# A change to a kernel

A Trainium2 kernel in Tile. Each change is traced through the code before it is run; then its result is given, and at the end why.

## The inputs

From the reference program:

~~~python
kernel_name = 'mk_macaron_d1_jaxref_r8_12f43a'
~~~

The reference program's inputs, by name, type and shape:

~~~text
L0_attn_x: float32 [8, 1024, 128]
L0_attn_w_q: float32 [128, 128]
L0_attn_w_k: float32 [128, 128]
L0_attn_w_v: float32 [128, 128]
L0_ffn_input_ids: int32 [2, 64]
L0_ffn_gate_w: float32 [16, 128]
L0_ffn_gate_b: float32 [16]
L0_ffn_w13: float32 [16, 128, 128]
L0_ffn_w2: float32 [16, 128, 64]
L0_ffn_w13_s: float32 [128, 128]
L0_ffn_w2_s: float32 [128, 64]
~~~

## The kernel

This version passes the check below. Parts that the changes do not touch are left out, as marked.

~~~python
import math
from contextlib import ExitStack
# ... lines 3 to 11 stand in the diff
PSUM = bass.MemoryType.PSUM
P = 128
TOPK = 4
ROUTE_SCALE = 2.5
LN_EPS = 1e-5
TAKEN = 3.0e38
PAD = -3.0e38
MASKED = -1.0e30
@with_exitstack
def kernel_body(
    ctx: ExitStack,
    tc: tile.TileContext,
    x: bass.AP,
    w_qkv: bass.AP,
    gate_w: bass.AP,
    gate_b: bass.AP,
    w_gate: bass.AP,
    w_up: bass.AP,
    w_sh: bass.AP,
# ... lines 31 to 36 stand in the diff
    B, S, D = x.shape
    E = gate_w.shape[1]
    I = w_sh_down.shape[0]
    NT = S // P
    GT = 4
    NG = NT // GT
    W = GT * P
    EI = E * I
    NP = EI // P
    SCALE = 1.0 / math.sqrt(D)
# ... lines 47 to 54 stand in the diff
    dram = ctx.enter_context(tc.tile_pool(name="dram", bufs=3, space=bass.MemoryType.DRAM))
    ps_all = ctx.enter_context(tc.tile_pool(name="ps_all", bufs=1, space=PSUM))
    psum = ps_all.tile([P, 8 * W], F32, name="psum")
    def bank(i, n=1):
        return psum[:, i * W : (i + n) * W]
    held = {n: set() for n in range(8)}
    by_age = [6, 7, 1, 2, 3, 4, 5]
    now = [-1]
    def other_bank():
        for n in by_age:
            free = not held[n] & {now[0] - 1, now[0], now[0] + 1} and now[0] >= 0
            if n > 5 or free:
                by_age.remove(n)
                by_age.append(n)
                return bank(n)
    def tiles_of(ap):
        return ap.rearrange("p (j q) -> p j q", q=P)
    ident = const.tile([P, P], F32, name="ident")
    make_identity(nc, ident)
    causal = const.tile([P, P], F32, name="causal")
    make_causal_mask(nc, causal, MASKED)
# ... lines 76 to 85 stand in the diff
        if g == 0:
            xs[b] = xpool.tile([P, NT, D], F32, tag="x", name=f"x{b}")
        tiles = slice(g * GT, (g + 1) * GT)
        nc.sync.dma_start(
            out=xs[b][:, tiles, :], in_=x[b].rearrange("(t p) d -> p t d", p=P)[:, tiles, :]
        )
    load_x(0, 0)
    SW = P // GT
    gw = const.tile([P, SW], F32, name="gw")
    nc.vector.memset(gw[:, E:], 0.0)
    nc.scalar.dma_start(out=gw[:, :E], in_=gate_w)
    gb = const.tile([P, E], F32, name="gb")
    nc.scalar.dma_start(out=gb, in_=gate_b.broadcast_to([P, E]))
    ws = const.tile([P, 2 * I], F32, name="ws")
# ... lines 100 to 102 left out
    for n in range(2):
        cols = slice(n * EI // 2, (n + 1) * EI // 2)
# ... lines 105 to 108 left out
    wd = const.tile([P, NP, D], F32, name="wd")
    nc.sync.dma_start(out=wd, in_=w_down.rearrange("(n p) d -> p n d", p=P))
    wsd = const.tile([P, 2, D], F32, name="wsd")
    for n in range(2):
        rows = slice(n * I, (n + 1) * I)
        nc.vector.memset(wsd[rows, 1 - n, :], 0.0)
        nc.sync.dma_start(out=wsd[rows, n, :], in_=w_sh_down)
    wqkv = const.tile([P, 3, D], F32, name="wqkv")
    cs = const.tile([P, 2, S], F32, name="cs")
    for n in range(19):
        nc.tensor.matmul(bank(2)[:, :P], ident, ident, start=True, stop=True)
    def stats(key, b, tiles):
# ... lines 121 to 137 stand in the diff
                xn[:, j, :], xs[b][:, t, :], mvs[key][:, t, 0:1], rstd[:, j : j + 1],
                ALU.subtract, ALU.mult,
            )
        return xn
    def transposed(key, g, xn, hT):
        pt = other_bank()
        for j in range(GT):
# ... lines 145 to 150 stand in the diff
            self.key = f"f{layer}_{b}"
        def norm_a(self):
            self.rstd = deviation(self.key, self.g)
        def norm_b(self):
            self.xn = normed(self.key, self.b, self.g, self.rstd)
        def turn(self):
            self.hT = ln.tile([P, W], F32, tag="hT", name=f"hT_{self.nm}")
            transposed(self.key, self.g, self.xn, self.hT)
        def route_a(self):
            lt = other_bank()[:, :P]
            for j in range(GT):
                nc.tensor.matmul(
# ... lines 163 to 169 stand in the diff
            nc.tensor.transpose(self.lg, self.lt, ident)
        def score(self):
            self.sc = small.tile([P, GT, E], F32, tag="sc", name=f"sc_{self.nm}")
            lg = self.lg.rearrange("p (j e) -> p j e", e=SW)[:, :, :E]
            nc.scalar.activation(self.sc, lg, AF.Exp, scale=-1.0)
# ... lines 175 to 181 stand in the diff
            self.m8 = small.tile([P, GT, 8], F32, tag="m8", name=f"m8_{self.nm}")
            for j in range(GT):
                nc.vector.max(self.m8[:, j, :], self.bi[:, j, :E])
            nc.vector.memset(self.m8[:, :, TOPK:], PAD)
        def top_b(self):
            self.rp = small.tile([P, GT, E + TOPK], F32, tag="rp", name=f"rp_{self.nm}")
            for j in range(GT):
                nc.vector.match_replace(
                    self.rp[:, j, :], self.m8[:, j, :], self.bi[:, j, :], TAKEN
                )
        def top_c(self):
# ... lines 193 to 199 stand in the diff
            nc.vector.scalar_tensor_tensor(
# ... lines 201 to 222 stand in the diff
            nc.tensor.matmul(
                bank(2 * (k % 2) + 1), wg[:, units], self.hT, start=True, stop=True
# ... lines 225 to 231 stand in the diff
            if self.n > 0 or k > 0:
                self.gate(k)
            nc.tensor.matmul(u_ps, wu[:, units], self.hT, start=True, stop=True)
            sg = work.tile([P, W], F32, tag="sg", name=f"sg_{nm}")
            nc.scalar.activation(sg, g_ps, AF.Silu)
            hid = self.hidT[:, k, :]
# ... lines 238 to 244 stand in the diff
            for j in tiles:
                nc.tensor.matmul(
                    self.y_of(j), self.hidT[:, k, j * P : (j + 1) * P], wd[:, k, :],
                    start=(k == 0 and self.n == 0 and j == tiles[0]),
                    stop=(k == NP - 1 and j == tiles[-1]),
                )
        def down_shared(self, tiles=range(GT)):
            for j in tiles:
                nc.tensor.matmul(
                    self.y_of(j), self.sh[:, j * P : (j + 1) * P], wsd[:, self.n % 2, :],
                    start=(self.n > 0 and j == tiles[0]), stop=False,
                )
        def add(self, tiles=range(GT), queue=nc.sync):
            n = 0 if tiles[0] == 0 else 1
            y = tiles_of(bank(n))[:, tiles[0] : tiles[-1] + 1, :]
            ts = slice(self.g * GT + tiles[0], self.g * GT + tiles[-1] + 1)
            xg = xs[self.b][:, ts, :]
            nc.vector.scalar_tensor_tensor(xg, y, 0.5, xg, ALU.mult, ALU.add)
            if self.layer == 1:
                queue.dma_start(
                    out=out[self.b].rearrange("(t p) d -> p t d", p=P)[:, ts, :], in_=xg
                )
    class Shared:
        def __init__(self, pair):
            self.pair = pair
# ... lines 270 to 284 stand in the diff
        def deviations(self):
            self.rstd = [deviation(self.key, g) for g in range(NG)]
            b = self.b
# ... lines 288 to 294 stand in the diff
            self.xn[g] = normed(self.key, self.b, g, self.rstd[g])
        def turn(self, g):
            transposed(self.key, g, self.xn[g], self.hT[:, g * W : (g + 1) * W])
        def project(self, w, g):
# ... lines 299 to 308 stand in the diff
            nc.gpsimd.tensor_tensor(other, other, cs[:, 1, cols], ALU.mult)
            nc.gpsimd.tensor_tensor(r[:, cols], r[:, cols], other, ALU.add)
        def values(self, g):
            pv = tiles_of(other_bank())
            for j in range(GT):
                t = g * GT + j
                nc.tensor.matmul(
                    pv[:, j, :], self.hT[:, t * P : (t + 1) * P], wqkv[:, 2, :],
                    start=True, stop=True,
                )
            nc.scalar.copy(self.v[:, g * GT : (g + 1) * GT, :], pv)
    class Query:
        def __init__(self, heads, i):
            self.h, self.i, self.b = heads, i, heads.b
            self.nm = f"{heads.b}_{i}"
        def scores(self, first):
            h, i = self.h, self.i
            width = self.width = (i + 1) * P
            s = self.s = bank(first, 2)
            for c in range(0, width, W):
                e = min(c + W, width)
                nc.tensor.matmul(
                    s[:, c:e], h.q[:, i * P : width], h.k[:, c:e], start=True, stop=True
# ... lines 332 to 342 stand in the diff
            )
        def turn(self, half):
            if half == 0:
                self.prT = att.tile([P, NT, P], F32, tag="prT", name=f"prT_{self.nm}")
                rl = self.h.rl[:, self.i : self.i + 1]
                nc.vector.reciprocal(rl, rl)
            k = half * GT
            n = min(GT, self.i + 1 - k)
            if n <= 0:
                return
            tp = tiles_of(other_bank())
            for j in range(n):
                nc.tensor.transpose(
                    tp[:, j, :], self.pr[:, (k + j) * P : (k + j + 1) * P], ident
                )
            if half == 0:
                nc.scalar.copy(self.prT[:, k : k + n, :], tp[:, :n, :])
            else:
                nc.vector.tensor_copy(self.prT[:, k : k + n, :], tp[:, :n, :])
        def attend(self):
            i = self.i
            o = other_bank()[:, :D]
            for j in range(i + 1):
                nc.tensor.matmul(
                    o, self.prT[:, j, :], self.h.v[:, j, :], start=(j == 0), stop=(j == i)
                )
            xt = xs[self.b][:, i, :]
            nc.vector.scalar_tensor_tensor(
# ... lines 371 to 392 stand in the diff
    hold((1,), (NPER - 1, "D0"), (NPER - 1, "D8"))
    for p in range(NPER):
        hold((0,), (p, "U1"), (p, "D8"))
# ... lines 396 to 455 stand in the diff
        if gr.layer == 1:
            for t in range(gr.g * GT, (gr.g + 1) * GT):
                assert done[gr.b, t] < when(p - 2, "U5")
        if p % 2 == 0:
            pair = Shared(groups[p : p + 2])
# ... lines 461 to 481 stand in the diff
    at(0, "D6", lambda: stats("f0_1", 1, range(GT, NT)))
    def load_attention():
        nc.sync.dma_start(out=wqkv, in_=w_qkv)
        nc.sync.dma_start(out=cs, in_=rope)
    def run(p, slot):
        now[0] = when(p, slot)
        for f in jobs.pop((p, slot), []):
            f()
    gr = groups[0]
    stats("f0_0", 0, range(GT))
    gr.norm_a()
    gr.norm_b()
    gr.turn()
    gr.route_a()
    gr.gate(0)
    gr.route_b()
    gr.score()
    gr.top_a()
# ... lines 500 to 506 stand in the diff
    for p, gr in enumerate(groups):
        run(p, "U0")
        for k in range(NP):
            gr.up(k)
            if p == 0 and k < 2:
                run(p, f"U{k + 1}")
                if k == 1:
                    gr.weigh(k)
            else:
                gr.weigh(k)
                run(p, f"U{k + 1}")
# ... lines 518 to 533 left out
        for slot in slots:
# ... lines 535 to 548 left out
):
# ... lines 550 to 552 left out
    x = np.asarray(L0_attn_x)
    B, S, D = x.shape
    E, I2, _ = L0_ffn_w13.shape
    I = I2 // 2
    def transposed(w):
        return np.ascontiguousarray(np.asarray(w).T)
    def halves(w):
        w = np.asarray(w)
        return np.concatenate([w[0::2], w[1::2]], axis=0)
    w_qkv = np.stack(
        [transposed(halves(L0_attn_w_q)), transposed(halves(L0_attn_w_k)), transposed(L0_attn_w_v)],
# ... lines 564 to 569 stand in the diff
    cos, sin = np.cos(angle), np.sin(angle)
    rope = np.stack(
        [np.concatenate([cos, cos], axis=0), np.concatenate([sin, -sin], axis=0)], axis=1
    )
    arrays = {
        "x": x,
        "w_qkv": w_qkv,
        "gate_w": transposed(L0_ffn_gate_w),
        "gate_b": np.asarray(L0_ffn_gate_b).reshape(1, E),
        "w_gate": transposed(w13[:, :I].reshape(E * I, D)),
        "w_up": transposed(w13[:, I:].reshape(E * I, D)),
        "w_sh": transposed(L0_ffn_w13_s),
# ... lines 582 to 587 stand in the diff
    args = [
        nc.dram_tensor(name, a.shape, mybir.dt.from_np(a.dtype), kind="ExternalInput").ap()
        for name, a in arrays.items()
    ]
    args.append(nc.dram_tensor("out_x", x.shape, F32, kind="ExternalOutput").ap())
    with tile.TileContext(nc) as tc:
        kernel_body(tc, *args)
    r = run_bass_kernel_spmd(nc, [arrays], core_ids=[0])
    return r.results[0]["out_x"]
~~~

## The check

Each version is built for the chip and then run in the instruction-level simulator with its race detector on. The run must end, and the outputs must be finite and agree with the reference within bounds. A version can fail by a data race, a semaphore race, a deadlock, NaN or inf, wrong values, a read of memory that it has not written, or a refusal by the build. The simulator fills memory that was never written with NaN and refuses most reads of bytes that still belong to an earlier tile. Tile gives a tile its slot at its first write; tiles of one tag take their slots in the order in which the code first writes them, while other ready work may be reordered; a deadlock over slots is found when the kernel is built. The race detector takes semaphore waits and drains, with what follows from them, as order. Queue order serves between TensorE's matmuls and transposes, except in the row-tile case below; on another engine it does not order a compute instruction's write after an earlier compute instruction's read, whatever the distance. It also counts as data races, when nothing orders them, two engines on one PSUM bank and 32-partition quadrant, reads included; two matmuls from different row tiles of one tiling mode into one bank and quadrant; and two Pool instructions in which different Q7 cores both read or both write the same 16 partitions, the cores being counted from each operand's start partition. A wait on an engine's compute instruction covers its earlier compute instructions. Most reads of SBUF or PSUM bytes last written under another tensor's name are refused, padding included.

## Change 1, to the kernel above

~~~diff
--- before.py
+++ after.py
@@ -3,9 +3,11 @@
 import concourse.bass as bass
 import concourse.tile as tile
 from concourse import mybir
-from concourse.masks import make_causal_mask, make_identity
+from concourse.ap import dram_disjoint_views
+from concourse.masks import make_causal_mask, make_identity, make_upper_triangular
 from concourse._compat import with_exitstack
 F32 = mybir.dt.float32
+I32 = mybir.dt.int32
 AF = mybir.ActivationFunctionType
 ALU = mybir.AluOpType
 AX = mybir.AxisListType
@@ -31,6 +33,7 @@
     w_down: bass.AP,
     w_sh_down: bass.AP,
     rope: bass.AP,
+    w_table: bass.AP,
     out: bass.AP,
 ):
     nc = tc.nc
@@ -47,8 +50,10 @@
     assert D == P and 2 * I == P and NG == 2 and B == 8
     const = ctx.enter_context(tc.tile_pool(name="const", bufs=1))
     xpool = ctx.enter_context(tc.tile_pool(name="xpool", bufs=5))
+    sort = ctx.enter_context(tc.tile_pool(name="sort", bufs=2))
+    store = ctx.enter_context(tc.tile_pool(name="store", bufs=1, space=bass.MemoryType.DRAM))
     ln = ctx.enter_context(tc.tile_pool(name="ln", bufs=2))
-    small = ctx.enter_context(tc.tile_pool(name="small", bufs=3))
+    small = ctx.enter_context(tc.tile_pool(name="small", bufs=2))
     work = ctx.enter_context(tc.tile_pool(name="work", bufs=3))
     big = ctx.enter_context(tc.tile_pool(name="big", bufs=2))
     att = ctx.enter_context(tc.tile_pool(name="att", bufs=2))
@@ -76,10 +81,34 @@
     neg_half = const.tile([P, GT], F32, name="neg_half")
     nc.gpsimd.memset(neg_half, -0.5)
     biased = []
-    for n in range(2):
+    for n in range(4):
         bi = const.tile([P, GT, E + TOPK], F32, name=f"biased{n}")
         nc.gpsimd.memset(bi[:, :, E:], PAD)
         biased.append(bi)
+    tri = const.tile([P, P], F32, name="tri")
+    make_upper_triangular(nc, tri, 1.0, diag=False)
+    ones = const.tile([P, P], F32, name="ones")
+    nc.gpsimd.memset(ones, 1.0)
+    CB = 2
+    CT = CB * NT
+    NS = CT * TOPK + E
+    counts_i = const.tile([P, CT], I32, name="counts_i")
+    nc.gpsimd.iota(counts_i, pattern=[[P, CT]], base=0, channel_multiplier=0)
+    number_i = const.tile([P, 1], I32, name="number_i")
+    nc.gpsimd.iota(number_i, pattern=[[0, 1]], base=0, channel_multiplier=1)
+    counts = const.tile([P, CT], F32, name="counts")
+    nc.gpsimd.tensor_copy(counts, counts_i)
+    number = const.tile([P, 1], F32, name="number")
+    nc.gpsimd.tensor_copy(number, number_i)
+    LEAD = 8
+    sums = []
+    for n in range(2):
+        sm = const.tile([P, LEAD + CT, E], F32, name=f"sums{n}")
+        nc.gpsimd.memset(sm[:, :LEAD, :], 0.0)
+        es = const.tile([P, LEAD + E], F32, name=f"esums{n}")
+        nc.gpsimd.memset(es[:, :LEAD], 0.0)
+        sums.append((sm, es))
+    zeros = sums[0][0][:, :LEAD, :].rearrange("p t e -> p (t e)")
     ctx.enter_context(tc.manual_schedule())
     xs, mvs = [None] * B, {}
     def load_x(b, g):
@@ -121,17 +150,17 @@
         if key not in mvs:
             mvs[key] = small.tile([P, NT, 2], F32, tag="mv", name=f"mv_{key}", bufs=16)
         for t in tiles:
-            st = small.tile([P, 6], F32, tag="st", name=f"st_{key}_{t}")
+            st = small.tile([P, 6], F32, tag="st", name=f"st_{key}_{t}", bufs=3)
             nc.vector.bn_stats(st, xs[b][:, t, :])
             nc.vector.bn_aggr(mvs[key][:, t, :], st)
     def deviation(key, g):
         tiles = slice(g * GT, (g + 1) * GT)
-        rstd = small.tile([P, GT], F32, tag="rstd", name=f"rs_{key}_{g}")
+        rstd = small.tile([P, GT], F32, tag="rstd", name=f"rs_{key}_{g}", bufs=6)
         nc.vector.tensor_scalar(rstd, mvs[key][:, tiles, 1], LN_EPS, None, ALU.add)
         nc.gpsimd.tensor_tensor(rstd, rstd, neg_half, ALU.pow)
         return rstd
-    def normed(key, b, g, rstd):
-        xn = ln.tile([P, GT, D], F32, tag=f"xn{key[0]}", name=f"xn_{key}_{g}")
+    def normed(key, b, g, rstd, tag="xn", bufs=3):
+        xn = ln.tile([P, GT, D], F32, tag=tag, name=f"xn_{key}_{g}", bufs=bufs)
         for j in range(GT):
             t = g * GT + j
             nc.vector.tensor_scalar(
@@ -145,6 +174,7 @@
             nc.tensor.transpose(tiles_of(pt)[:, j, :], xn[:, j, :], ident)
         nc.scalar.copy(hT, pt)
     class Group:
+        chunk = None
         def __init__(self, layer, b, g, n):
             self.layer, self.b, self.g, self.n = layer, b, g, n
             self.nm = f"{layer}_{b}_{g}"
@@ -163,7 +193,7 @@
                     lt[j * SW : (j + 1) * SW, :], gw, self.hT[:, j * P : (j + 1) * P],
                     start=True, stop=True, tile_position=(0, j * SW),
                 )
-            self.lt = small.tile([P, P], F32, tag="lt", name=f"lt_{self.nm}", bufs=2)
+            self.lt = small.tile([P, P], F32, tag="lt", name=f"lt_{self.nm}", bufs=1)
             nc.scalar.copy(self.lt, lt)
         def route_b(self):
             self.lg = other_bank()[:, :P]
@@ -175,7 +205,7 @@
         def top_a(self):
             nc.vector.tensor_scalar(self.sc, self.sc, 1.0, None, ALU.add)
             nc.vector.reciprocal(self.sc, self.sc)
-            self.bi = biased[self.n % 2]
+            self.bi = biased[self.n % 2 + (2 if self.chunk else 0)]
             nc.vector.tensor_tensor(
                 self.bi[:, :, :E], self.sc, gb.unsqueeze(1).broadcast_to([P, GT, E]), ALU.add
             )
@@ -193,7 +223,7 @@
             sel = small.tile([P, GT, E], F32, tag="sel", name=f"sel_{self.nm}")
             nc.vector.tensor_tensor(sel, self.rp[:, :, :E], self.bi[:, :, :E], ALU.not_equal)
             nc.vector.tensor_tensor(sel, sel, self.sc, ALU.mult)
-            tot = small.tile([P, GT], F32, tag="tot", name=f"tot_{self.nm}")
+            tot = small.tile([P, GT], F32, tag="tot", name=f"tot_{self.nm}", bufs=3)
             nc.vector.tensor_reduce(tot, sel, AX.X, ALU.add)
             nc.vector.reciprocal(tot, tot)
             self.comb = small.tile([P, E, GT], F32, tag="comb", name=f"comb_{self.nm}")
@@ -201,22 +231,27 @@
                 self.comb.rearrange("p e t -> p t e"), sel, ROUTE_SCALE,
                 tot.unsqueeze(2).broadcast_to([P, GT, E]), ALU.mult, ALU.mult,
             )
-        def spread(self, parts=2):
+        def spread(self):
             n = E * GT
             ct = other_bank()[:, :P]
             nc.tensor.transpose(ct[:n, :], self.comb.rearrange("p e t -> p (e t)"), ident)
-            cT = small.tile([P, P], F32, tag="cT", name=f"cT_{self.nm}", bufs=2)
+            cT = small.tile([P, P], F32, tag="cT", name=f"cT_{self.nm}", bufs=1)
             nc.scalar.copy(cT[:n, :], ct[:n, :])
             cd = dram.tile([E, W], F32, tag="cd", name=f"cd_{self.nm}")
             nc.sync.dma_start(out=cd.rearrange("e (t p) -> (e t) p", p=P), in_=cT[:n, :])
-            pairs = cd.rearrange("(n h) s -> h n s", h=2)
-            self.cb = big.tile([P, NP, W], F32, tag="cb", name=f"cb_{self.nm}")
+            self.pairs = cd.rearrange("(n h) s -> h n s", h=2)
+            self.cb = [None] * 2
+        def load_weights(self, half, parts=1):
+            N = NP // 2
+            cb = big.tile([P, N, W], F32, tag="cb", name=f"cb_{self.nm}_{half}")
+            self.cb[half] = cb
             for q in range(parts):
-                ns = slice(q * NP // parts, (q + 1) * NP // parts)
+                ns = slice(q * N // parts, (q + 1) * N // parts)
+                src = slice(half * N + ns.start, half * N + ns.stop)
                 for h in range(2):
                     nc.sync.dma_start(
-                        out=self.cb[h * I : (h + 1) * I, ns, :],
-                        in_=pairs[h, ns, :].unsqueeze(0).broadcast_to([I, NP // parts, W]),
+                        out=cb[h * I : (h + 1) * I, ns, :],
+                        in_=self.pairs[h, src, :].unsqueeze(0).broadcast_to([I, N // parts, W]),
                     )
         def gate(self, k):
             units = slice(k * P, (k + 1) * P)
@@ -225,7 +260,7 @@
             )
         def up(self, k):
             if k == 0:
-                self.hidT = big.tile([P, NP, W], F32, tag="hidT", name=f"hidT_{self.nm}")
+                self.hidT = big.tile([P, NP, W], F32, tag="hidT", name=f"hidT_{self.nm}", bufs=1)
             nm = f"{self.nm}_{k}"
             units = slice(k * P, (k + 1) * P)
             g_ps, u_ps = bank(2 * (k % 2) + 1), bank(2 * (k % 2))
@@ -238,7 +273,9 @@
             nc.vector.tensor_tensor(hid, u_ps, sg, ALU.mult)
         def weigh(self, k):
             hid = self.hidT[:, k, :]
-            nc.gpsimd.tensor_tensor(hid, hid, self.cb[:, k, :], ALU.mult)
+            cb = self.cb[2 * k // NP][:, k % (NP // 2), :]
+            engine = nc.vector if self.n >= NPER - 4 and k % 2 else nc.gpsimd
+            engine.tensor_tensor(hid, hid, cb, ALU.mult)
         def y_of(self, j):
             return bank(0 if self.n < NPER - 1 or j < GT // 2 else 1)[:, j * P : (j + 1) * P]
         def down(self, k, tiles=range(GT)):
@@ -270,15 +307,243 @@
         def up(self):
             self.h = work.tile([P, W], F32, tag="sh", name=f"sh_{self.pair[0].nm}", bufs=1)
             for n, gr in enumerate(self.pair):
-                nc.tensor.matmul(bank(5 - n), ws, gr.hT, start=True, stop=True)
-            for n, gr in enumerate(self.pair):
-                s_ps = bank(5 - n)
+                s_ps = other_bank()
+                nc.tensor.matmul(s_ps, ws, gr.hT, start=True, stop=True)
                 ss = work.tile([P, W], F32, tag="sg", name=f"ss_{gr.nm}")
                 nc.scalar.activation(ss[I:, :], s_ps[:I, :], AF.Silu)
                 nc.vector.tensor_tensor(
                     self.h[n * I : (n + 1) * I, :], s_ps[I:, :], ss[I:, :], ALU.mult
                 )
                 gr.sh = self.h
+    class SortedGroup(Group):
+        def __init__(self, layer, b, g, n, chunk):
+            super().__init__(layer, b, g, n)
+            self.chunk = chunk
+            self.tiles = slice(n * GT, (n + 1) * GT)
+            self.got = {}
+        def norm_b(self):
+            self.xn = normed(self.key, self.b, self.g, self.rstd, "xnc", CB * NG + 2)
+        def turn(self):
+            self.hT = ln.tile([P, W], F32, tag="hTs", name=f"hT_{self.nm}", bufs=3)
+            transposed(self.key, self.g, self.xn, self.hT)
+        def top_c(self):
+            chosen = self.chunk.chosen[:, self.tiles, :]
+            nc.vector.tensor_tensor(chosen, self.rp[:, :, :E], self.bi[:, :, :E], ALU.not_equal)
+            sel = small.tile([P, GT, E], F32, tag="sel", name=f"sel_{self.nm}")
+            nc.vector.tensor_tensor(sel, chosen, self.sc, ALU.mult)
+            tot = small.tile([P, GT], F32, tag="tot", name=f"tot_{self.nm}", bufs=3)
+            nc.vector.tensor_reduce(tot, sel, AX.X, ALU.add)
+            nc.vector.reciprocal(tot, tot)
+            nc.vector.scalar_tensor_tensor(
+                self.chunk.comb[:, self.tiles, :], sel, 0.5 * ROUTE_SCALE,
+                tot.unsqueeze(2).broadcast_to([P, GT, E]), ALU.mult, ALU.mult,
+            )
+        def shared_up(self):
+            p = other_bank()
+            nc.tensor.matmul(p, ws, self.hT, start=True, stop=True)
+            ss = work.tile([P, W], F32, tag="sg", name=f"ss_{self.nm}")
+            nc.scalar.activation(ss[I:, :], p[:I, :], AF.Silu)
+            self.h = work.tile([P, W], F32, tag="hs", name=f"sh_{self.nm}", bufs=2)
+            nc.vector.tensor_tensor(self.h[:I, :], p[I:, :], ss[I:, :], ALU.mult)
+        def shared(self):
+            y = other_bank()
+            for j in range(GT):
+                cols = slice(j * P, (j + 1) * P)
+                nc.tensor.matmul(
+                    y[:, cols], self.h[:I, cols], wsd[:I, 0, :], start=True, stop=True
+                )
+            tiles = slice(self.g * GT, (self.g + 1) * GT)
+            xg = xs[self.b][:, tiles, :]
+            nc.vector.scalar_tensor_tensor(xg, tiles_of(y), 0.5, xg, ALU.mult, ALU.add)
+            self.kept = dram.tile([P, GT, D], F32, tag="kept", name=f"kept_{self.nm}", bufs=8)
+            nc.sync.dma_start(out=self.kept, in_=xg)
+        def fetch(self):
+            self.x = sort.tile([P, GT, D], F32, tag="xr", name=f"xr_{self.nm}", bufs=1)
+            nc.sync.dma_start(out=self.x, in_=self.kept)
+        def gather(self, j, k):
+            if k == 0:
+                self.got[j] = sort.tile([P, TOPK, D], F32, tag="got", name=f"got_{self.nm}_{j}")
+            t = self.n * GT + j
+            nc.gpsimd.indirect_dma_start(
+                out=self.got[j][:, k, :], out_offset=None, in_=self.chunk.results,
+                in_offset=bass.IndirectOffsetOnAxis(ap=self.chunk.place[:, t, k : k + 1], axis=0),
+            )
+        def gathered(self, j):
+            t = self.n * GT + j
+            xt = self.x[:, j, :]
+            for k in range(TOPK):
+                nc.vector.scalar_tensor_tensor(
+                    xt, self.got[j][:, k, :], self.chunk.weight[:, t, k : k + 1], xt,
+                    ALU.mult, ALU.add,
+                )
+            if j == GT - 1:
+                tiles = slice(self.g * GT, (self.g + 1) * GT)
+                nc.sync.dma_start(
+                    out=out[self.b].rearrange("(t p) d -> p t d", p=P)[:, tiles, :], in_=self.x
+                )
+    class Chunk:
+        def __init__(self, n, layer, batches):
+            self.n = n
+            self.groups = [
+                SortedGroup(layer, b, g, NG * m + g, self)
+                for m, b in enumerate(batches) for g in range(NG)
+            ]
+            self.rows = store.tile([NS * P, D], F32, name=f"rows{n}")
+            self.views = dram_disjoint_views(self.rows, CT * TOPK)
+            self.results = store.tile([NS * P, D], F32, name=f"results{n}")
+        def clear(self, part, parts):
+            n = NS * P // parts
+            nc.sync.dma_start(
+                out=self.rows[part * n : (part + 1) * n, :].rearrange("(p a) d -> p a d", p=P),
+                in_=zeros.unsqueeze(1).broadcast_to([P, n // P, D]),
+            )
+        def begin(self):
+            n = self.n
+            self.chosen = sort.tile([P, CT, E], F32, tag="chosen", name=f"chosen{n}", bufs=1)
+            self.comb = sort.tile([P, CT, E], F32, tag="combc", name=f"combc{n}", bufs=1)
+        def sums_of(self, k, steps, first):
+            for m, d in enumerate(steps):
+                a, b = sums[m % 2][k], sums[(m + 1) % 2][k]
+                n = a.shape[1] - LEAD
+                nc.vector.tensor_tensor(
+                    b[:, LEAD:], a[:, LEAD:], a[:, LEAD - d : LEAD - d + n], ALU.add
+                )
+            return sums[len(steps) % 2][k]
+        def count(self):
+            flat = self.chosen.rearrange("p t e -> p (t e)")
+            pk = other_bank()
+            n = CT * E
+            nc.tensor.matmul(pk[:, :n], ones, flat, start=True, stop=True)
+            nc.tensor.matmul(pk[:, n : 2 * n], tri, flat, start=True, stop=True)
+            nc.vector.tensor_copy(
+                sums[0][0][:, LEAD:, :], pk[:, :n].rearrange("p (t e) -> p t e", e=E)
+            )
+            at = self.at = sort.tile([P, CT, E], F32, tag="at", name=f"at{self.n}", bufs=1)
+            run_ = self.sums_of(0, (1, 2, 4, 8), None)
+            nc.vector.tensor_tensor(
+                at, pk[:, n : 2 * n].rearrange("p (t e) -> p t e", e=E),
+                run_[:, LEAD - 1 : LEAD - 1 + CT, :], ALU.add,
+            )
+            tot = run_[:, LEAD + CT - 1, :]
+            above = work.tile([P, E, CT], F32, tag="sg", name=f"above{self.n}")
+            nc.vector.tensor_tensor(
+                above, tot.unsqueeze(2).broadcast_to([P, E, CT]),
+                counts.unsqueeze(1).broadcast_to([P, E, CT]), ALU.is_gt,
+            )
+            nc.vector.tensor_reduce(sums[0][1][:, LEAD:], above, AX.X, ALU.add)
+            ends = self.ends = self.sums_of(1, (1, 2, 4, 8), None)
+            base = small.tile([P, E], F32, tag="base", name=f"base{self.n}", bufs=1)
+            nc.vector.tensor_scalar(
+                base, ends[:, LEAD - 1 : LEAD - 1 + E], float(P), 1.0, ALU.mult, ALU.add
+            )
+            upto = small.tile([P, E], F32, tag="upto", name=f"upto{self.n}", bufs=1)
+            nc.vector.tensor_scalar(upto, ends[:, LEAD:], number, None, ALU.is_le)
+            owner = small.tile([P, 1], F32, tag="owner", name=f"owner{self.n}", bufs=1)
+            nc.vector.tensor_reduce(owner, upto, AX.X, ALU.add)
+            self.owners = small.tile([P, SW], F32, tag="owners", name=f"ows{self.n}", bufs=1)
+            nc.vector.tensor_scalar(
+                self.owners, owner.broadcast_to([P, SW]), E - 1.0, None, ALU.min
+            )
+            nc.vector.tensor_tensor(
+                at, at, base.unsqueeze(1).broadcast_to([P, CT, E]), ALU.add
+            )
+            nc.vector.tensor_tensor(at, at, self.chosen, ALU.mult)
+        def places(self):
+            self.top = sort.tile([P, CT, 8], F32, tag="top8", name=f"top8_{self.n}")
+            for t in range(CT):
+                nc.vector.max(self.top[:, t, :], self.at[:, t, :])
+            self.place = sort.tile([P, CT, TOPK], I32, tag="place", name=f"place{self.n}")
+            nc.vector.tensor_scalar(
+                self.place, self.top[:, :, :TOPK], -1.0, None, ALU.add
+            )
+            op = other_bank()[:SW, :P]
+            nc.tensor.matmul(op, self.owners, ident, start=True, stop=True)
+            self.owner = sort.tile([1, P], I32, tag="owner", name=f"owner_i{self.n}")
+            nc.vector.tensor_scalar(self.owner, op[:1, :], float(D), None, ALU.mult)
+        def weights(self, m):
+            if m == 0:
+                self.weight = sort.tile([P, CT, TOPK], F32, tag="wk", name=f"wk{self.n}")
+            tiles = slice(m * GT, (m + 1) * GT)
+            eq = work.tile([P, GT, TOPK, E], F32, tag="sg", name=f"eq{self.n}_{m}")
+            shape = [P, GT, TOPK, E]
+            nc.vector.tensor_tensor(
+                eq, self.at[:, tiles, :].unsqueeze(2).broadcast_to(shape),
+                self.top[:, tiles, :TOPK].unsqueeze(3).broadcast_to(shape), ALU.is_equal,
+            )
+            nc.vector.tensor_tensor(
+                eq, eq, self.comb[:, tiles, :].unsqueeze(2).broadcast_to(shape), ALU.mult
+            )
+            nc.vector.tensor_reduce(self.weight[:, tiles, :], eq, AX.X, ALU.add)
+        def scatter(self, t, k):
+            nc.gpsimd.indirect_dma_start(
+                out=self.views[t * TOPK + k],
+                out_offset=bass.IndirectOffsetOnAxis(ap=self.place[:, t, k : k + 1], axis=0),
+                in_=self.groups[t // GT].xn[:, t % GT, :], in_offset=None,
+            )
+    class Rows:
+        def __init__(self, chunk, i):
+            self.chunk, self.i, self.nm = chunk, i, f"{chunk.n}_{i}"
+        def load(self):
+            self.x, self.w = [], []
+            for h in range(2):
+                q = 2 * self.i + h
+                x = sort.tile([P, GT, D], F32, tag="xs", name=f"xs{self.nm}_{h}")
+                nc.sync.dma_start(
+                    out=x,
+                    in_=self.chunk.rows[q * W : (q + 1) * W, :].rearrange("(t p) d -> p t d", p=P),
+                )
+                w = sort.tile([P, GT, 2 * D], F32, tag="wt", name=f"wt{self.nm}_{h}", bufs=4)
+                _, rows = nc.values_load_multi_w_load_instructions(
+                    self.chunk.owner[0:1, q * GT : (q + 1) * GT], engines=[mybir.EngineType.SP],
+                    min_val=0, max_val=(E - 1) * D,
+                    skip_runtime_bounds_check_because="the owner is held below the number of experts",
+                )
+                for j, row in enumerate(rows):
+                    nc.sync.dma_start(out=w[:, j, :], in_=w_table[bass.ds(row, D), :])
+                self.x.append(x)
+                self.w.append(w)
+        def turn(self):
+            self.hT = []
+            for h in range(2):
+                hT = ln.tile([P, W], F32, tag="hTs", name=f"hTs{self.nm}_{h}", bufs=3)
+                pt = other_bank()
+                for j in range(GT):
+                    nc.tensor.transpose(tiles_of(pt)[:, j, :], self.x[h][:, j, :], ident)
+                (nc.scalar.copy, nc.vector.tensor_copy)[h](hT, pt)
+                self.hT.append(hT)
+        def up(self):
+            self.h = work.tile([P, W], F32, tag="hs", name=f"hs{self.nm}", bufs=2)
+            for h in range(2):
+                p = other_bank()
+                for j in range(GT):
+                    cols = slice(j * P, (j + 1) * P)
+                    nc.tensor.matmul(
+                        p[:, cols], self.w[h][:, j, :D], self.hT[h][:, cols], start=True, stop=True
+                    )
+                ss = work.tile([P, W], F32, tag="sg", name=f"sq{self.nm}_{h}")
+                nc.scalar.activation(ss[I:, :], p[:I, :], AF.Silu)
+                nc.vector.tensor_tensor(
+                    self.h[h * I : (h + 1) * I, :], p[I:, :], ss[I:, :], ALU.mult
+                )
+        def down(self):
+            ps = [other_bank(), other_bank()]
+            for j in range(GT):
+                for h in range(2):
+                    rows, cols = slice(h * I, (h + 1) * I), slice(j * P, (j + 1) * P)
+                    nc.tensor.matmul(
+                        ps[h][:, cols], self.h[rows, cols], self.w[h][rows, j, D:],
+                        start=True, stop=True, tile_position=(h * I, 0),
+                    )
+            for h in range(2):
+                q = 2 * self.i + h
+                y = sort.tile([P, GT, D], F32, tag="ysb", name=f"ysb{self.nm}_{h}", bufs=2)
+                (nc.scalar.copy, nc.vector.tensor_copy)[h](y, tiles_of(ps[h]))
+                nc.sync.dma_start(
+                    out=self.chunk.results[q * W : (q + 1) * W, :].rearrange(
+                        "(t p) d -> p t d", p=P
+                    ),
+                    in_=y,
+                )
     class Heads:
         def __init__(self, b):
             self.b, self.key = b, f"a{b}"
@@ -288,7 +553,7 @@
             self.q = att.tile([P, S], F32, tag="q", name=f"q_{b}")
             self.k = att.tile([P, S], F32, tag="k", name=f"k_{b}")
             self.v = att.tile([P, NT, D], F32, tag="v", name=f"v_{b}")
-            self.rl = small.tile([P, NT], F32, tag="rl", name=f"rl_{b}")
+            self.rl = small.tile([P, NT], F32, tag="rl", name=f"rl_{b}", bufs=3)
             self.hT = ln.tile([P, S], F32, tag="hTa", name=f"hT_{self.key}", bufs=1)
             self.xn = [None] * NG
         def norm(self, g):
@@ -299,10 +564,10 @@
             nm = f"{'qk'[w]}_{self.b}_{g}"
             r = (self.q, self.k)[w]
             cols = slice(g * W, (g + 1) * W)
-            p = bank(5 - w)
+            p = other_bank()
             nc.tensor.matmul(p, wqkv[:, w, :], self.hT[:, cols], start=True, stop=True)
             H = D // 2
-            other = work.tile([P, W], F32, tag="ot", name=f"o_{nm}", bufs=2)
+            other = work.tile([P, W], F32, tag="sg", name=f"o_{nm}")
             nc.scalar.copy(other[:H, :], p[H:, :])
             nc.scalar.copy(other[H:, :], p[:H, :])
             nc.vector.tensor_tensor(r[:, cols], p, cs[:, 0, cols], ALU.mult)
@@ -332,11 +597,11 @@
                 )
             diag = s[:, i * P : width]
             nc.vector.tensor_tensor(diag, diag, causal, ALU.add)
-            top = self.top = small.tile([P, 1], F32, tag="top", name=f"top_{self.nm}")
+            top = self.top = small.tile([P, 1], F32, tag="top", name=f"top_{self.nm}", bufs=4)
             nc.vector.tensor_reduce(top, s[:, :width], AX.X, ALU.max)
             nc.vector.tensor_scalar(top, top, -SCALE, None, ALU.mult)
         def exp(self):
-            self.pr = att.tile([P, S], F32, tag="pr", name=f"pr_{self.nm}", bufs=3)
+            self.pr = att.tile([P, S], F32, tag="pr", name=f"pr_{self.nm}")
             nc.scalar.activation(
                 self.pr[:, : self.width], self.s[:, : self.width], AF.Exp, bias=self.top,
                 scale=SCALE, accum_out=self.h.rl[:, self.i : self.i + 1],
@@ -371,22 +636,24 @@
                 xt, o, self.h.rl[:, i : i + 1], xt, ALU.mult, ALU.add
             )
             stats(f"f1_{self.b}", self.b, [i])
-    LAG = 4
-    order = [(0, b) for b in range(LAG)]
-    for b in range(LAG, B):
-        order += [(1, b - LAG), (0, b)]
-    order += [(1, b) for b in range(B - LAG, B)]
+    SCATTER = (58, 50)
+    GATHER = ((18 * 16 + 11, 50), (18 * 19 + 8, 58))
+    SORTED = 2 * CB
+    order = [(0, b) for b in range(B)] + [(1, b) for b in range(SORTED, B)]
     NPER = NG * len(order)
     groups = [
         Group(layer, b, g, 2 * n + g) for n, (layer, b) in enumerate(order) for g in range(NG)
     ]
     heads = [Heads(b) for b in range(B)]
+    chunks = [Chunk(n, 1, range(n * CB, (n + 1) * CB)) for n in range(SORTED // CB)]
     jobs = {}
     def at(p, slot, *fs):
         jobs.setdefault((p, slot), []).extend(fs)
     slots = [f"U{k}" for k in range(NP + 1)] + [f"D{k}" for k in range(NP + 1)]
     def when(p, slot):
         return p * len(slots) + slots.index(slot)
+    def place_of(n):
+        return n // len(slots), slots[n % len(slots)]
     def hold(banks, first, last):
         for n in banks:
             held[n] |= set(range(when(*first), when(*last) + 1))
@@ -396,60 +663,49 @@
         hold((1,), (p, "U1"), (p, "U8"))
         hold((2, 3), (p, "U1"), (p, "D1"))
     turn_of = {(gr.layer, gr.b, gr.g): p for p, gr in enumerate(groups)}
-    queue = [(b, i) for b in range(B) for i in range(NT)]
     starts, done = {}, {}
-    for p in range(3, 29):
-        for n in range(2 if p in (15, 21) or (p % 2 == 0 and p != 26) else 3):
-            if not queue:
-                continue
-            b, i = queue.pop(0)
-            starts.setdefault(b, p)
-            q = Query(heads[b], i)
-            s, first, e, t0, t1, a = (
-                ((p, "U7"), 4, (p, "D0"), (p, "D3"), (p, "D5"), (p, "D7")),
-                ((p, "D2"), 2, (p, "D5"), (p, "D8"), (p + 1, "U0"), (p + 1, "U2")),
-                ((p, "D4"), 4, (p, "D7"), (p + 1, "U3"), (p + 1, "U4"), (p + 1, "U5")),
-            )[n]
-            at(*s, lambda q=q, first=first: q.scores(first))
-            hold((first, first + 1), s, e)
-            at(*e, q.exp)
-            at(*t0, lambda q=q: q.turn(0))
-            at(*t1, lambda q=q: q.turn(1))
-            at(*a, q.attend)
-            done[b, i] = when(*a)
-    assert not queue
+    for n in range(B * NT):
+        b, i, p = n // NT, n % NT, 3 + n // 4
+        starts.setdefault(b, p)
+        q = Query(heads[b], i)
+        s, first, e, t0, t1, a = (
+            ((p, "U2"), 4, (p, "U4"), (p, "U6"), (p, "U7"), (p, "D0")),
+            ((p, "U6"), 4, (p, "U8"), (p, "D2"), (p, "D3"), (p, "D5")),
+            ((p, "D2"), 2, (p, "D4"), (p, "D7"), (p, "D8"), (p + 1, "U1")),
+            ((p, "D5"), 4, (p, "D7"), (p + 1, "U2"), (p + 1, "U3"), (p + 1, "U5")),
+        )[n % 4]
+        at(*s, lambda q=q, first=first: q.scores(first))
+        hold((first, first + 1), s, e)
+        at(*e, q.exp)
+        at(*t0, lambda q=q: q.turn(0))
+        at(*t1, lambda q=q: q.turn(1))
+        at(*a, q.attend)
+        done[b, i] = when(*a)
     for b in range(B):
         h, st = heads[b], starts[b]
-        ready = when(turn_of[0, b, 1] + 1, "U7")
-        if b == 0:
-            p0, p1 = st - 1, st - 1
-            places = ("U8", "D0", "D2", "D3", "D5", "D6", "D7", "D8")
-        else:
-            p0, p1 = st - 2, st - 1
-            places = ("D0", "D3", "D5", "D8", "U1", "U4", "U5", "U6")
-        assert ready < when(p0, places[0])
-        at(p0, places[0], h.deviations)
-        at(p0, places[1], lambda h=h: h.norm(0))
-        at(p0, places[2], lambda h=h: h.norm(1))
-        at(p0, places[3], lambda h=h: h.turn(0))
-        at(p1, places[4], lambda h=h: h.turn(1))
+        p = st - 1
+        assert when(turn_of[0, b, 1] + 1, "U7") < when(p, "U8")
+        at(p, "U8", h.deviations)
+        at(p, "D0", lambda h=h: h.norm(0))
+        at(p, "D2", lambda h=h: h.norm(1))
+        at(p, "D3", lambda h=h: h.turn(0))
+        at(p, "D5", lambda h=h: h.turn(1))
         for w in range(2):
-            for p, slot, g in ((p1, places[5 + w], 0), (st, ("U4", "U5")[w], 1)):
-                at(p, slot, lambda h=h, w=w, g=g: h.project(w, g))
-                hold((5 - w,), (p, slot), (p, slot))
-        at(p1, places[7], lambda h=h: h.values(0))
+            at(p, ("D6", "D7")[w], lambda h=h, w=w: h.project(w, 0))
+            at(st, ("U4", "U5")[w], lambda h=h, w=w: h.project(w, 1))
+        at(p, "D8", lambda h=h: h.values(0))
         at(st, "U6", lambda h=h: h.values(1))
     for p, gr in enumerate(groups):
         steps = (
             gr.norm_a, gr.norm_b, gr.turn, gr.route_a, gr.route_b, gr.score, gr.top_a, gr.top_b,
-            gr.top_c, gr.spread,
+            gr.top_c, gr.spread, lambda gr=gr: gr.load_weights(0), lambda gr=gr: gr.load_weights(1),
         )
         if p == 1:
             steps = steps[1:]
-            places = [(0, s) for s in ("U3", "U5", "U6", "U8", "D0", "D1", "D2", "D3", "D6")]
+            places = [(0, s) for s in ("U3", "U5", "U6", "U8", "D0", "D1", "D2", "D3", "D4", "D5", "D6")]
         else:
             places = [(p - 2, s) for s in ("U5", "D1", "D4", "D5", "D7", "D7", "D8", "D8")]
-            places += [(p - 1, "U1"), (p - 1, "U3")]
+            places += [(p - 1, "U1"), (p - 1, "U3"), (p - 1, "U6"), (p - 1, "D3")]
         if p > 0:
             for f, place in zip(steps, places):
                 at(*place, f)
@@ -461,21 +717,67 @@
             if p == 0:
                 at(0, "D0", pair.up)
                 at(0, "D3", gr.down_shared)
-                hold((4, 5), (0, "D0"), (0, "D1"))
             else:
                 jobs[p, "U0"] = [pair.up] + jobs.get((p, "U0"), [])
-                hold((4, 5), (p, "U0"), (p, "U1"))
         if gr.layer == 0:
             t = gr.g * GT
             for s in ("U5", "U7"):
                 at(p + 1, s, lambda b=gr.b, t=t: stats(f"a{b}", b, (t, t + 1)))
                 t += 2
+    PER = len(slots)
+    for c, chunk in enumerate(chunks):
+        first = 5 + 4 * c
+        at(first, "U6", chunk.begin)
+        for m, gr in enumerate(chunk.groups):
+            p = first + m
+            for t in range(gr.g * GT, (gr.g + 1) * GT):
+                assert done[gr.b, t] < when(p, "U6"), (gr.b, t)
+            steps = (
+                gr.norm_a, gr.norm_b, gr.turn, gr.route_a, gr.shared_up, gr.route_b, gr.score,
+                gr.shared, gr.top_a, gr.top_b, gr.top_c,
+            )
+            places = ("U6", "U7", "D0", "D1", "D2", "D3", "D3", "D4", "D4", "D5", "D6")
+            for f, s in zip(steps, places):
+                at(p, s, f)
+        p = first + 3
+        at(p, "D7", chunk.count)
+        at(p, "D8", chunk.places)
+        for m in range(CB * NG):
+            at(p + 1, f"U{m + 3}", lambda chunk=chunk, m=m: chunk.weights(m))
+        for n in range(10):
+            at(first - 4 + n // 3, f"D{n % 3 + 2}", lambda chunk=chunk, n=n: chunk.clear(n, 10))
+        n0 = when(p + 1, "U0")
+        for n in range(CT * TOPK):
+            at(*place_of(n0 + n * SCATTER[c] // 64), lambda chunk=chunk, n=n: chunk.scatter(n // TOPK, n % TOPK))
+        n1 = n0 + SCATTER[c] + 3
+        for i in range(NS // 8):
+            r = Rows(chunk, i)
+            m = n1 + 3 + 3 * i
+            at(*place_of(m - 3), r.load)
+            at(*place_of(m), r.turn)
+            at(*place_of(m + 1), r.up)
+            at(*place_of(m + 3), r.down)
+        n2 = max(n1 + 3 + 3 * (NS // 8) + 2, GATHER[c][0])
+        for m, gr in enumerate(chunk.groups):
+            for j in range(GT):
+                for k in range(TOPK):
+                    n = (m * GT + j) * TOPK + k
+                    if j == 0 and k == 2:
+                        at(*place_of(n2 + n * GATHER[c][1] // 64), gr.fetch)
+                    at(
+                        *place_of(n2 + n * GATHER[c][1] // 64),
+                        lambda gr=gr, j=j, k=k: gr.gather(j, k),
+                    )
+                at(
+                    *place_of(n2 + n * GATHER[c][1] // 64 + 2),
+                    lambda gr=gr, j=j: gr.gathered(j),
+                )
     for b in range(2, B):
         p = turn_of[0, b, 0]
         for g in range(NG):
-            at(p - 4, "D8", lambda b=b, g=g: load_x(b, g))
+            at(p - 3, "D2", lambda b=b, g=g: load_x(b, g))
             at(
-                p + g - 3, "D6",
+                p + g - 3, "D8" if g == 0 else "D6",
                 lambda b=b, g=g: stats(f"f0_{b}", b, range(g * GT, (g + 1) * GT)),
             )
     at(0, "U4", lambda: stats("f0_1", 1, range(GT)))
@@ -500,7 +802,7 @@
     gr.top_b()
     gr.top_c()
     jobs[0, "U2"] = [
-        lambda: gr0.spread(4), lambda: stats("f0_0", 0, range(GT, NT)), groups[1].norm_a,
+        lambda: gr0.spread(), lambda: gr0.load_weights(0, 2), lambda: gr0.load_weights(1, 2), lambda: stats("f0_0", 0, range(GT, NT)), groups[1].norm_a,
         lambda: load_x(1, 1), load_attention, lambda: gr0.weigh(0),
     ] + jobs.get((0, "U2"), [])
     gr0 = gr
@@ -564,6 +866,7 @@
         axis=1,
     )
     w13 = np.asarray(L0_ffn_w13)
+    w2t = np.asarray(L0_ffn_w2).transpose(0, 2, 1)
     i = np.arange(D // 2, dtype=np.float32)
     theta = np.power(np.float32(10000.0), np.float32(-2.0) * (i - np.float32(1.0)) / np.float32(D))
     angle = np.arange(S, dtype=np.float32)[None, :] * theta[:, None]
@@ -582,6 +885,9 @@
         "w_down": np.asarray(L0_ffn_w2).transpose(0, 2, 1).reshape(E * I, D),
         "w_sh_down": transposed(L0_ffn_w2_s),
         "rope": rope,
+        "w_table": np.concatenate(
+            [w13.transpose(0, 2, 1)] + [np.concatenate([w2t, w2t], axis=1)], axis=2
+        ).reshape(E * D, 2 * D),
     }
     arrays = {f"in_{name}": np.ascontiguousarray(a) for name, a in arrays.items()}
     nc = bacc.Bacc("TRN2", target_bir_lowering=False, num_devices=1)
~~~

### Trace

1. Inventory, in the diff's order.
 - Imports and I32; a new input `w_table`.
 - Pools `sort` (2) and `store` (DRAM, 1); `small` goes from 3 to 2.
 - Constants: four `biased`, `tri`, `ones`, `counts`, `number`, `sums`, and `zeros` (a view).
 - Retagged `st`, `rstd`, `xn`, `lt`, `tot`, `cT`; `cb` halved, `hidT` to one slot; late odd `weigh` on Vector.
 - `Shared.up` and `project` use `other_bank()`; `ot` becomes `sg`; `pr` drops to 2.
 - New `SortedGroup`, `Chunk`, `Rows`; a new order of 12 pairs, so NPER = 24; a new attention timetable.
 - Host: `w_table` of [E*D, 2D].

2. Sizes. Slots U0..U8 with `NP + 1` names give NP = 8, so E = 16, I = 64, SW = 32. CT = 16, NS = 64+16 = 80, and `rows` has 10240 rows. `clear` covers 1024 rows ten times, with a = 8; `zeros` is 8*16 = 128 wide = D. `Rows` i = 0..9 gives q = 0..19, 20*512 = 10240. The shapes agree.

3. SBUF space is close, so bytes per partition are added.
 - const: 2336 (masks, neg_half, biased) + 1024 + 192 + 3264 + 704 + 12288 (wg, wu, wd) + 1024 + 1536 + 8192 = 30560. xpool 20480.
 - sort: 6144 + xs 4096 + wt 16384 + ysb 4096 + xr 2048 + got 4096 = 36864.
 - ln: 6144+12288+4096+6144+4096 = 32768. small about 5376. work 12288.
 - big 16384+16384 = 32768. att 40960.
 - Total 212064, against about 208 KiB after the descriptor scratch stated in the Trainium skill's SBUF page. It fits by about 800 bytes on the printed tiles.

4. Is the sort arithmetic right? `pk` takes 2*256 = 512 columns, one bank; both groups start and stop, so clearing bits harms nothing. Doubling with steps 1, 2, 4, 8 reads back to LEAD-8 = 0, whose lead was memset; four steps end in `sums[0]`. `run_[LEAD-1:...]` is the exclusive sum. `above` counts t with tot > 128t, the ceiling up to 2048 tokens. The slot total is at most 79, below 80. `at` is place+1 where chosen and 0 elsewhere, so the first four of `max` are the chosen ones. All values stay below 2^24. Unused slots get owner 15 by `E - 1.0, None, ALU.min`, and their rows hold zeros.

5. Is the expert algebra right? `w_table` row block e holds w13 transposed (gate, up) and w2 transposed twice, so `self.w[h][rows, j, D:]` finds w2 on partitions 0..63 or 64..127, matching `self.h[rows, cols]`. The factor 0.5 is in `0.5 * ROUTE_SCALE` and in `shared`. `wsd[:I, 0, :]` is `w_sh_down`, not the zero half.

6. Do row tiles meet in one bank? `ps = [other_bank(), other_bank()]`: the first choice moves to the end of `by_age`, and banks 6 and 7 are always eligible, so the two differ. All h = 0 matmuls go to `ps[0]`, all h = 1 to `ps[1]`. A later reuse waits for the evacuating copy.

7. Can an `other_bank` result be overwritten while needed? Only `self.lg` crosses a slot: for p = 1, `route_b` is at U8 and `score` at D0, and `pair.up` runs before `score` in D0 with two bank calls. At that point 1, 2, 3 are held but 4 and 5 are free (attention starts at p = 3), so 4, 5, 6, 7 are available; `lg` is the newest and two others are taken. Elsewhere `route_b` and `score` are adjacent in one slot.

8. Slot lifetimes on the timetable (18 slots a period).
 - xpool: b = 5 loads at (7, D2), after `shared` of b = 0 at (6, D4). b = 6 at p = 9 follows (8, D4); b = 7 at p = 11 follows (10, D4).
 - `xn`: D0, D1, D2 allocate three; D3 frees before another.
 - `xnc` (6): chunk 1's third at (11, U7) reuses group 0's, whose 16 scatters end 13 slots after (9, U0).
 - `cb`: half 0 is reloaded at U6 after `weigh(3)`; half 1 at D3 after `weigh(7)`.
 - `pr`: U4–U7, U8–D3, D4–D8, D7–U3: two at most.

9. Rows, chunk 0: n0 = 162, n1 = 223, turns at 226+3i. `wt` holds two Rows; load i+2 falls in the slot of down i. Jobs are appended per Rows, so down i, turn i+1, load i+2 is the order, and the slots are free. `xs` is similar: turn i precedes load i+1. `hTs` at 225–227: one from the sorted group plus two, three in all. `hs` at 227: two, both read by 229; the next is at 230.

10. Gathers: chunk 0 starts at max(258, 299) = 299, after the last down at 256. `xr` has one slot: m = 2 fetches at floor(34*50/64) = 26, while group 1's last `gathered` is at 24+2 = 26. It was appended earlier, so it runs first. With 58 both are 30, in the same order. Chunk 1 starts at 350, where chunk 0's last `gathered` also stands, appended first. The end is 409 < 432.

11. Dependencies of data: `done[0,3]` = (4, U5) precedes (5, U6); `done[2,3]` = (8, U5) precedes (9, U6). Dense b = 4 starts at p = 16, after done (13, U5). `combc` has one slot: its weights end at (9, U6), before chunk 1's `top_c` at (9, D6). Attention needs k for i ≤ 3 in its first period, and g = 1 is projected by U5.

12. Operands: GpSimd touches no PSUM in the new lines; `iota` and `memset` are on SBUF. `place` and `owner` are I32 outputs in SBUF. Vector pairs `p[I:]`, `ss[I:]` both start at 64, only one being PSUM. Indirect DMA is issued from GpSimd, as the Trainium skill's DMA page requires, and the indices of one scatter are unique.

13. Are scatters ordered against `clear` and `load`? They write `self.views[t * TOPK + k]` of `dram_disjoint_views(self.rows, ...)`, while `clear` and `load` use `self.rows`. Each place is unique, so scatters do not collide with each other. How the views keep order with `self.rows` is in the unprinted helper; the printed lines show no lost edge.

14. Weighing: no printed line gives a fault. The riskiest access is the load of `self.chunk.rows` after 64 scatters through views; unique places by `at * chosen` close overlap, while the order against the base rests on the helper. Space is tight but fits. The forecast is a pass.

Verdict before the run: it passes the check (chance of passing: 77 in 100).

### Result

The version passed the check.

## Why change 1 passed

A near version deadlocked:

~~~text
DeadlockException: Deadlock detected!
Tile xr_1_0_1_7568 (needed by I-7569, InstDMACopy from kernel.py::362) is waiting for a slot of tag 'xr' of pool 'sort' (bufs=1); all of that tag's slots are held by xr_1_0_0_6961.
Tile ysb1_8_0_7728 (needed by I-7729, InstTensorCopy from kernel.py::542) is waiting for a slot of tag 'ysb' of pool 'sort' (bufs=2); all of that tag's slots are held by ysb1_7_0_7601, ysb1_7_1_7604.
If the tiles on a line above must be live at the same time, raise bufs= for their tag or give some of them another tag.
  line 901, in kernel: with tile.TileContext(nc) as tc:
~~~

From that version to this one (the hunks that bear on the fault; 3 others are left out):

~~~diff
--- before.py
+++ after.py
@@ -640,5 +638,5 @@
             stats(f"f1_{self.b}", self.b, [i])
     SCATTER = (58, 50)
-    GATHER = ((18 * 16 + 11, 50), (18 * 19, 62))
+    GATHER = ((18 * 16 + 11, 50), (18 * 19 + 8, 58))
     SORTED = 2 * CB
     order = [(0, b) for b in range(B)] + [(1, b) for b in range(SORTED, B)]
@@ -772,5 +770,5 @@
                     )
                 at(
-                    *place_of(n2 + (n + 3) * GATHER[c][1] // 64 + 1),
+                    *place_of(n2 + n * GATHER[c][1] // 64 + 2),
                     lambda gr=gr, j=j: gr.gathered(j),
                 )
~~~

The tightest place is `xr`, one slot shared by every sorted group. A group's `fetch` may be written only after the previous group's `gathered(3)`, which reads `self.x` and stores it.

The line that keeps this is `*place_of(n2 + n * GATHER[c][1] // 64 + 2)`, with n = 16m+15 at that point; the next `fetch` stands at n = 16m+18. At rate 50 the pairs are 13 and 14, 26 and 26, 38 and 39. At 58 they are 15 and 16, 30 and 30, 44 and 45. In the ties the earlier group's job was appended first. Chunk 1 starts at 350, where chunk 0's last `gathered` stands (299+49+2), and fetches at 351.

The near version used `(n + 3) * GATHER[c][1] // 64 + 1`. Then n+3 equals the fetch's own 16m+18, so `gathered(3)` always fell one slot later: 15 against 14 in the first group. The message says exactly this: `xr_1_0_1_7568` waits, `xr_1_0_0_6961` holds. Its chunk 1 start, `18 * 19`, also fetched at 343, before 351; that second collision was not run.

The `ysb` line is likely a consequence: those stores are queued on `nc.sync` behind the blocked fetch (slot 313; downs 7 and 8 at 314 and 317). The slot rule comes from the message and the order from the code.

On a chip. No chip run of this version is shown, and a pass in the simulator leaves that open.

The trace in hindsight. The forecast was right. Step 10 decided it: it compared the fetch at floor(34*50/64) = 26 with the last `gathered` at 24+2 = 26, settled the tie by append order, and did the same for 30 at rate 58 and for 350 between the chunks. Step 1 is loose: of the six tiles it calls retagged only `xn` gets a new tag, and the other five only a new `bufs`. Recounted: 212064 bytes, a margin of about 800, and 79 slots at most. Step 10 left unsaid that `gather(1, 0)` at 3 precedes `gathered(0)` at 4, so `self.got[j]` must be kept per j. Step 13 rested on the unprinted `dram_disjoint_views`; the pass settles for the simulator that the scatters are ordered with `clear` and `load`, and that the space suffices.

To carry over. When a hand-written timetable shares a one-slot tag between successive groups, compute for every group and rate the slot of the last reader and of the next first write, and settle each tie by the order in which the jobs were appended.
